# A change to a kernel

A Trainium2 kernel in raw Bass for eight cores. Each change is traced through the code before it is run; then its result is given, and at the end why.

## The inputs

From the reference program:

~~~python
kernel_name = 'mk_seq_postln_d1_jaxref_r4_db0c2b'
~~~

The reference program's inputs, by name, type and shape, before any split over the cores:

~~~text
L0_attn_hidden_states: float32 [2, 2048, 512]
L0_attn_Wq: float32 [512, 512]
L0_attn_bq: float32 [512]
L0_attn_Wk: float32 [256, 512]
L0_attn_bk: float32 [256]
L0_attn_Wv: float32 [256, 512]
L0_attn_bv: float32 [256]
L0_attn_Wo: float32 [512, 512]
L0_attn_bo: float32 [512]
L0_attn_rand_matrix: float32 [16, 32]
L0_ffn_gate_W_packed: int32 [4096, 256]
L0_ffn_gate_scales: float32 [4096, 16]
L0_ffn_up_W_packed: int32 [4096, 256]
L0_ffn_up_scales: float32 [4096, 16]
L0_ffn_down_W_packed: int32 [512, 2048]
L0_ffn_down_scales: float32 [512, 128]
~~~

## The kernel

This version passes the check below. Parts that the changes do not touch are left out, as marked.

~~~python
from contextlib import ExitStack
import concourse.bass as bass
from concourse import mybir
ALU = mybir.AluOpType
ACT = mybir.ActivationFunctionType
AX = mybir.AxisListType
F32 = mybir.dt.float32
F16 = mybir.dt.float16
I32 = mybir.dt.int32
U16 = mybir.dt.uint16
P = 128
CORES = 8
HID = 512
# ... lines 14 to 16 left out
D = HID // HEADS
E = D // 2
BATCH = 2
SEQ = 2048
TOKENS = BATCH * SEQ
MLP = 4096
TB = TOKENS // CORES
QUARTERS = SEQ // TB
TT = TB // P
KT = HID // P
KVW = KV_HEADS * D
QKV = HID + 2 * KVW
HALF_HEADS = HEADS // 2
HALF_ROWS = TB // 2
QK_JOBS = (KVW + HID) // P
JOBS_OF = (range(0, 4), range(4, 6))
NORM_HEADS = KV_HEADS + HEADS
# ... lines 34 to 38 left out
UC = 512
UNIT_KINDS = (("hidden", 0), ("hidden", 1), ("hidden", 2), ("down", 0), ("hidden", 3), ("down", 1))
UPC = len(UNIT_KINDS)
ALL_UNITS = CHUNKS * UPC
UW = 2 * UC
# ... lines 44 to 52 stand in the diff
G_SCALE = X1_SCALE * FFN_SCALE
FP4_BITS = 2.0 ** 14
LN_EPS = 1e-5
NORM_EPS = 1e-6
TWO_PI = 6.283185307179586
HALF_TURN = 3.1415925
ROUND = 1.5 * 2.0 ** 23
GELU_C = 0.7978845608028654
GELU_A = 0.044715
# ... lines 62 to 65 left out
C_SIGN = C_ONES4 + 4
C_BIAS = C_SIGN + 1
C_END = C_BIAS + QK_JOBS
BOTH = ((0, HALF_ROWS), (HALF_ROWS, TB))
STEPS = ([(0, lo, hi) for lo, hi in BOTH] + [(c, 0, TB) for c in range(1, CHUNKS - 1)] +
         [(CHUNKS - 1, lo, hi) for lo, hi in BOTH])
TURNS = [(c, nt, lo, hi) for c, lo, hi in STEPS for nt in range(NT)]
# ... lines 73 to 76 left out
    return max(t for t, (c, _, lo, hi) in enumerate(TURNS) if c == chunk and (row is None or lo <= row < hi))
# ... lines 78 to 81 left out
class Own:
    def __init__(self, eng, sem):
        self.eng, self.sem, self.n = eng, sem, 0
# ... lines 85 to 87 left out
    def wait(self, but=0):
        self.eng.wait_ge(self.sem, self.n - but)
    def done(self, ins):
        self.tick(ins)
        self.wait()
def build(nc, xblk, x_rows, wqkv_d, wo_d, r_d, consts_d, bv_d, bo_d, table_d, codes_d, scales_d, out):
    with ExitStack() as ctx:
        def sb(name, cols, dt=F32):
            return ctx.enter_context(nc.sbuf_tensor(name, [P, cols], dt))
        def sem(name):
            return ctx.enter_context(nc.semaphore(name))
        def carve(t, off, cols, dt=F32):
            size = 2 if t.dtype == F16 else 4
            nbytes = cols * (2 if dt in (F16, U16) else 4)
            v = t[:, off // size:(off + nbytes) // size]
            return v if t.dtype == dt else v.bitcast(dt)
        WCOLS = QKV // 2
        PART = KT * WCOLS
        ZA = sb("zone_a", HALF_HEADS * KV_HEADS * TT * D)
        ZB = sb("zone_b", QK_JOBS * 3 * TB)
        ZC = sb("zone_c", 2 * 2 * PART, F16)
# ... lines 109 to 128 stand in the diff
        MISC = sb("misc", sum(n for _, n in misc_cols))
        part_of, at = {}, 0
        for name, n in misc_cols:
            part_of[name] = MISC[:, at:at + n]
            at += n
        cst, bv, bo, stat = (part_of[n] for n in ("cst", "bv", "bo", "stat"))
        biases, scratch, turns = (part_of[n] for n in ("biases", "scratch", "turns"))
        rdir = part_of["rdir"]
        norms = part_of["norms"].rearrange("p (t n) -> p t n", t=TT)
        score = part_of["score"].rearrange("p (u n) -> p u n", u=UNITS)
# ... lines 139 to 148 stand in the diff
        weights = [W0[:, :], carve(ZA, 0, WBUF, F16), carve(ZB, 0, WBUF, F16)]
        wqkv = ZC[:, :].rearrange("p (c h k n) -> p c h k n", c=2, h=2, k=KT)
        zbuf = carve(ZC, 0, 2 * TB).rearrange("p (b n) -> p b n", b=2)
        gelu = carve(ZC, 8 * TB, 2 * TB).rearrange("p (b n) -> p b n", b=2)
        inter32 = carve(ZC, 16 * TB, 2 * TB).rearrange("p (b n) -> p b n", b=2)
# ... lines 154 to 168 stand in the diff
            base = ((u % UPC) * 2 + half) * UW
            return weights[(u // UPC) % 3][:, base:base + UW]
        def hidden_weight(c, m, kt, half, nt):
            base = (kt % 2) * UC + (kt // 2 * 2 + m) * P
# ... lines 173 to 175 left out
        def two(t, n, cols):
            return t[:, (n % 2) * cols:(n % 2 + 1) * cols]
        def by_nibble(v):
            return v.rearrange("p (n c) -> p n c", n=2)
        bank = [ctx.enter_context(nc.psum_tensor(f"bank{b}", [P, 512], F32))[:, :] for b in range(8)]
        job, value_bank, norm_bank = bank[0:4] + bank[2:4], bank[4:6], bank[6]
        feat = (bank[0:2], bank[7:8])
        row_bank = bank[4:8]
        gate, up, down = bank[0:2], bank[2:4], bank[4:8]
        x_loaded = [sem(f"x_loaded_{k}") for k in range(KT)]
# ... lines 186 to 202 stand in the diff
        feat_ready, feat_used = sem("feat_ready"), sem("feat_used")
        ang_ready = sem("ang_ready")
        dif_ready, dif_ready_pool, dif_used = sem("dif_ready"), sem("dif_ready_pool"), sem("dif_used")
        sin_ready, sin2_ready = sem("sin_ready"), sem("sin2_ready")
# ... lines 207 to 213 stand in the diff
        weight_hi, weight_lo = sem("weight_hi"), sem("weight_lo")
        gate_ready, up_ready = sem("gate_ready"), sem("up_ready")
        gate_squared, z_ready, tanh_ready = sem("gate_squared"), sem("z_ready"), sem("tanh_ready")
        inter_ready, inter_hi, inter_lo = sem("inter_ready"), sem("inter_hi"), sem("inter_lo")
        down_ready = sem("down_ready")
        out_ready, out_written = sem("out_ready"), sem("out_written")
        own_sem, own_dq_sem = sem("vector_own"), sem("vector_own_dequant")
        block = ctx.enter_context(nc.Block())
# ... lines 222 to 231 stand in the diff
            eng.wait_ge(score_ready, half * TT + tt + 1)
            eng.wait_ge(value_used, tt // 2 + 1)
            shape = [P, HALF_HEADS // 2, KV_HEADS, D]
            lo = quarter * (HALF_HEADS // 2)
            hi = lo + HALF_HEADS // 2
            own_nc.tensor_tensor(
                prod[half][:, lo:hi, :, tt, :],
                score[:, half * TT + tt, :].rearrange("p (h g) -> p h g", g=KV_HEADS)[:, lo:hi, :].unsqueeze(3)
                .to_broadcast(shape),
                val[:, tt, :].rearrange("p (g d) -> p g d", d=D).unsqueeze(1).to_broadcast(shape),
                ALU.mult).then_inc(done, 1)
        def difference(eng, own_nc, u, done):
            half, tt = divmod(u, TT)
            eng.wait_ge(ang_ready, tt // 2 + 1 if half == 0 else 3)
            ge(eng, dif_used, u - 3)
            first = KV_HEADS * E if half == 0 else 0
            shape = [P, HALF_HEADS, KV_HEADS, E]
            own_nc.tensor_tensor(
                dif[:, u % 4, :].rearrange("p (h g e) -> p h g e", h=HALF_HEADS, g=KV_HEADS),
                ang[half][:, tt, first:first + HALF_HEADS * E].rearrange("p (h e) -> p h e", e=E).unsqueeze(2)
# ... lines 252 to 259 stand in the diff
            order = [n for step, n in (POOL_ORDER if pool else VECTOR_ORDER) if step == "product"]
            return max(i + 1 for i, n in enumerate(order) if n < below)
        @block.sync
        def _(sp):
            def load_weights(c, k):
                sp.dma_start(wraw[:, c, k, :], wqkv_d[c, k]).then_inc(wraw_loaded[c][k], 16)
            for k in range(KT):
                sp.dma_start(xs[:, k, :], xblk[:, k * TB:(k + 1) * TB]).then_inc(x_loaded[k], 16)
                load_weights(0, k)
            sp.dma_start(cst, consts_d).then_inc(constants_loaded, 16)
            sp.dma_start(rdir, r_d).then_inc(constants_loaded, 16)
            sp.dma_start(TAB[:, :], table_d).then_inc(table_loaded, 16)
            for k in range(KT):
                load_weights(1, k)
            sp.dma_start(bv, bv_d.partition_broadcast(P)).then_inc(biases_loaded, 16)
            sp.dma_start(bo, bo_d.partition_broadcast(P)).then_inc(biases_loaded, 16)
            def load_unit(u):
                ge(sp, c16_ready, u - 1)
                sp.dma_start(two(CODES, u, UC), codes_d[u]).then_inc(codes_loaded[u % 2], 16)
                ge(sp, w32_ready, u - 1)
# ... lines 280 to 290 stand in the diff
                sp.dma_start(out[rt * P:(rt + 1) * P, :], rows[:, rt, :]).then_inc(out_written, 16)
            sp.wait_ge(out_written, 16 * TT)
        @block.gpsimd
        def _(pool):
# ... lines 295 to 305 stand in the diff
                                        ALU.subtract).then_inc(weight_lo, 1)
            def inter_low(t):
                _, nt, lo, hi = TURNS[t]
                pool.wait_ge(inter_hi, t + 1)
                nc.gpsimd.tensor_tensor(inter[:, nt, 1, lo:hi], inter32[:, t % 2, lo:hi], inter[:, nt, 0, lo:hi],
# ... lines 311 to 318 stand in the diff
            for t in range(LAST):
                for step, n in POOL_EARLY.get(t, ()):
                    steps[step](n)
                for u in units_of_turn(t)[:1]:
                    weight_low(u)
                inter_low(t)
                for u in units_of_turn(t)[1:]:
                    weight_low(u)
        @block.scalar
        def _(act):
            def weights_high(c, k):
                act.wait_ge(wraw_loaded[c][k], 16)
                nc.scalar.activation(wqkv[:, c, 0, k, :], wraw[:, c, k, :], ACT.Copy, scale=W_SCALE).then_inc(wqkv_hi, 1)
# ... lines 332 to 340 stand in the diff
                nc.scalar.activation(norms[:, :, heads],
                                     norm_bank[:, 0:TT * NORM_HEADS].rearrange("p (t n) -> p t n", t=TT)[:, :, heads],
                                     ACT.Sqrt).then_inc(norm_ready, 1)
            def sine(u):
                if u in POOL_DIFFERENCES:
                    act.wait_ge(dif_ready_pool, differences_by(True, u + 1))
                else:
                    act.wait_ge(dif_ready, differences_by(False, u + 1))
                nc.scalar.activation(dif[:, u % 4, :], dif[:, u % 4, :], ACT.Sin, scale=HALF_TURN).then_inc(sin_ready, 1)
                act.wait_ge(sin_ready, u + 1)
                nc.scalar.activation(dif[:, u % 4, :], dif[:, u % 4, :], ACT.Square).then_inc(sin2_ready, 1)
            def rescore(u):
# ... lines 353 to 368 stand in the diff
                                     ACT.Copy, scale=X1_SCALE).then_inc(x1_hi, 1)
            def narrow(u):
                act.wait_ge(codes_loaded[u % 2], 16 * (u // 2 + 1))
                ge(act, w32_ready, u - 1)
                nc.scalar.activation(two(C16, u, UC),
                                     two(CODES, u, UC).bitcast(U16).rearrange("p (n two) -> p n two", two=2)[:, :, 0],
                                     ACT.Copy).then_inc(c16_ready, 1)
            def weight_high(u):
# ... lines 377 to 385 left out
                nc.scalar.activation(unit_weights(u, 0), two(W32, u, UW), ACT.Copy).then_inc(weight_hi, 1)
            def gate_square(t):
                _, _, lo, hi = TURNS[t]
                act.wait_ge(gate_ready, t + 1)
                ge(act, inter_ready, t - 1)
                nc.scalar.activation(zbuf[:, t % 2, lo:hi], gate[t % 2][:, lo:hi], ACT.Square,
                                     scale=GELU_A ** 0.5 / G_SCALE).then_inc(gate_squared, 1)
            def tanh(t):
                _, _, lo, hi = TURNS[t]
                act.wait_ge(z_ready, t + 1)
                nc.scalar.activation(zbuf[:, t % 2, lo:hi], zbuf[:, t % 2, lo:hi], ACT.Tanh,
                                     scale=GELU_C / G_SCALE).then_inc(tanh_ready, 1)
            def inter_high(t):
                _, nt, lo, hi = TURNS[t]
                act.wait_ge(inter_ready, t + 1)
                ge(act, down_ready, downs_before(t - NT + 1))
                nc.scalar.activation(inter[:, nt, 0, lo:hi], inter32[:, t % 2, lo:hi], ACT.Copy).then_inc(inter_hi, 1)
            for k in range(KT):
# ... lines 404 to 412 stand in the diff
                for step, n in SCALAR_EARLY.get(t, ()):
                    steps[step](n)
                for u in units_of_turn(t):
                    narrow(u)
                gate_square(t)
                for u in units_of_turn(t - 1):
                    weight_high(u)
                tanh(t)
                for step, n in SCALAR_BETWEEN.get(t, ()):
                    steps[step](n)
                inter_high(t)
        @block.vector
        def _(dve):
            own = Own(dve, own_sem)
            own_dq = Own(dve, own_dq_sem)
            def weights_low(c, k):
                dve.wait_ge(wqkv_hi, c * KT + k + 1)
                nc.vector.scalar_tensor_tensor(wqkv[:, c, 1, k, :], wraw[:, c, k, :], W_SCALE, wqkv[:, c, 0, k, :],
                                               ALU.mult, ALU.subtract).then_inc(wqkv_lo, 1)
# ... lines 432 to 450 stand in the diff
                dve.wait_ge(squared, k + 1)
                for c in range(2):
                    last = nc.vector.scalar_tensor_tensor(ring32[k][:, c * TB:(c + 1) * TB], job[k], biases[:, k:k + 1],
# ... lines 454 to 459 stand in the diff
                    bv.unsqueeze(1).to_broadcast([P, 2, KVW]), ALU.mult, ALU.add).then_inc(value_used, 1)
# ... lines 461 to 467 stand in the diff
                bank_ = feat[half][n % 2]
                count = tiles.stop - tiles.start
# ... lines 470 to 473 left out
                own.done(nc.vector.tensor_tensor(
                    mine.rearrange("p (t h e) -> p t h e", t=count, e=E),
                    bank_.rearrange("p (t h e) -> p t h e", t=count, e=E),
                    norms[:, tiles, heads].unsqueeze(3).to_broadcast([P, count, heads.stop - heads.start, E]), ALU.mult))
                own.done(nc.vector.tensor_scalar(turns, mine, ROUND, None, ALU.add))
                nc.vector.scalar_tensor_tensor(mine, turns, ROUND, mine, ALU.subtract, ALU.subtract).then_inc(ang_ready, 1)
                dve.wait_ge(ang_ready, n + 1)
            def scores(u):
# ... lines 482 to 492 stand in the diff
                of_pair = lambda base: stat[:, base + pair.start:base + pair.stop]
                y, t, v4 = of_pair(36), of_pair(40), of_pair(32)
                own.done(nc.vector.tensor_scalar(v4, var, LN_EPS, 4.0, ALU.add, ALU.mult))
                own.tick(nc.vector.tensor_scalar(t.bitcast(I32), v4.bitcast(I32), 1, None, ALU.logical_shift_right))
                own.tick(nc.vector.tensor_scalar(of_pair(44), var, LN_EPS, 16.0, ALU.add, ALU.mult))
                own.wait(but=1)
                own.tick(nc.vector.tensor_scalar(y.bitcast(I32), t.bitcast(I32), -1.0, RSQRT_SEED, ALU.mult, ALU.add))
                own.tick(nc.vector.tensor_scalar(of_pair(48), var, LN_EPS, 64.0, ALU.add, ALU.mult))
                own.wait()
                for v in (48, 44, 32):
                    for rt in pair:
                        y, t = stat[:, 36 + rt:37 + rt], stat[:, 40 + rt:41 + rt]
                        if v != 48:
                            own.wait(but=1)
                        own.tick(nc.vector.tensor_scalar(t, y, y, stat[:, v + rt:v + rt + 1], ALU.mult, ALU.mult))
                    for rt in pair:
                        y, t = stat[:, 36 + rt:37 + rt], stat[:, 40 + rt:41 + rt]
                        own.wait(but=1)
                        own.tick(nc.vector.scalar_tensor_tensor(y, t, -3.0, y, ALU.add, ALU.mult))
            def moments(rt, psum, scale):
                own.done(nc.vector.scalar_tensor_tensor(rows[:, rt, :], psum, scale, rows[:, rt, :], ALU.mult, ALU.add))
                own.done(nc.vector.bn_stats(stat[:, 6 * rt:6 * rt + 6], rows[:, rt, :]))
                nc.vector.memset(scratch, 0.0)
                own.done(nc.vector.bn_aggr(stat[:, 24 + 2 * rt:26 + 2 * rt], stat[:, 6 * rt:6 * rt + 6]))
            def standardise(rt):
# ... lines 518 to 527 stand in the diff
                    own.wait(but=1 - rt % 2)
                    standardise(rt).then_inc(x1_ready, 1)
            def second_moments(half):
                pair = (2 * half, 2 * half + 1)
                for rt in pair:
                    t = last_turn(CHUNKS - 1, rt * P)
                    dve.wait_ge(down_ready, downs_before(t) + rt - TURNS[t][2] // P + 1)
                    own.tick(nc.vector.scalar_tensor_tensor(rows[:, rt, :], down[rt], 1.0 / (INTER_SCALE * FFN_SCALE),
                                                            rows[:, rt, :], ALU.mult, ALU.add))
                for rt in pair:
                    own.wait(but=1)
                    own.tick(nc.vector.bn_stats(stat[:, 6 * rt:6 * rt + 6], rows[:, rt, :]))
                for rt in pair:
                    own.wait(but=1)
                    own.tick(nc.vector.bn_aggr(stat[:, 24 + 2 * rt:26 + 2 * rt], stat[:, 6 * rt:6 * rt + 6]))
                own.wait()
            def second_norm(half):
                inverse_root(half)
                for rt in (2 * half, 2 * half + 1):
                    own.wait(but=1 - rt % 2)
                    standardise(rt).then_inc(out_ready, 1)
            def keep_low(rt):
                dve.wait_ge(x1_hi, rt + 1)
                nc.vector.scalar_tensor_tensor(
                    xt[:, 1, :, rt * P:(rt + 1) * P], row_bank[rt].rearrange("p (k n) -> p k n", k=KT), X1_SCALE,
                    xt[:, 0, :, rt * P:(rt + 1) * P], ALU.mult, ALU.subtract).then_inc(x1_lo, 1)
            def decode(u):
                dve.wait_ge(c16_ready, u + 1)
                ge(dve, w32_ready, u - 1)
                bits = two(BITS, u, UW)
                for nib in range(2):
                    shift = 9 - 4 * nib
                    cols = slice(nib * UC, (nib + 1) * UC)
                    own_dq.tick(nc.vector.tensor_scalar(bits[:, cols], two(C16, u, UC), shift, 0x0E00,
                                                        ALU.logical_shift_left, ALU.bitwise_and))
                    own_dq.tick(nc.vector.tensor_scalar(SIGN[:, cols], two(C16, u, UC), shift + 3, 0x8000,
# ... lines 564 to 566 left out
            def rescale(u):
                own_dq.wait()
                dve.wait_ge(scales_loaded[u % 2], 16 * (u // 2 + 1))
                ge(dve, weight_lo, u - 1)
                nc.vector.scalar_tensor_tensor(
                    by_nibble(two(W32, u, UW)), by_nibble(two(BITS, u, UW).bitcast(F16)), FP4_BITS * FFN_SCALE,
                    two(SCL, u, UC).unsqueeze(1).to_broadcast([P, 2, UC]), ALU.mult, ALU.mult).then_inc(w32_ready, 1)
            def dequantise(u):
                decode(u)
                rescale(u)
# ... lines 577 to 586 stand in the diff
            for t in range(LAST):
                for step, n in VECTOR_EARLY.get(t, ()):
                    steps[step](n)
                _, _, lo, hi = TURNS[t]
# ... lines 591 to 593 left out
                nc.vector.scalar_tensor_tensor(zbuf[:, b, lo:hi], zbuf[:, b, lo:hi], 1.0, gate[b][:, lo:hi],
                                               ALU.add, ALU.mult).then_inc(z_ready, 1)
# ... lines 596 to 598 left out
                own.done(nc.vector.scalar_tensor_tensor(gelu[:, b, lo:hi], zbuf[:, b, lo:hi], 1.0, gate[b][:, lo:hi],
                                                        ALU.add, ALU.mult))
                dve.wait_ge(up_ready, t + 1)
                ge(dve, inter_lo, t - 1)
                nc.vector.scalar_tensor_tensor(inter32[:, b, lo:hi], up[b][:, lo:hi], 0.5 * INTER_SCALE / G_SCALE ** 2,
                                               gelu[:, b, lo:hi], ALU.mult, ALU.mult).then_inc(inter_ready, 1)
# ... lines 605 to 611 left out
        def _(pe):
# ... lines 613 to 620 left out
            def project_heads(part):
                if part == 1:
                    pe.wait_ge(rotated, len(JOBS_OF[0]))
                for kt in range(KT):
                    pe.wait_ge(x_lo, kt + 1)
                    pe.wait_ge(wqkv_lo, part * KT + kt + 1)
                    for k in JOBS_OF[part]:
                        col = (k - JOBS_OF[part].start) * P
                        for a, b in HALVES:
                            last = nc.tensor.matmul(job[k], wqkv[:, part, a, kt, col:col + P], xt[:, b, kt, :],
                                                    start=(kt == 0 and a + b == 0), stop=(kt == KT - 1 and a == 1))
                        if kt == KT - 1:
                            last.then_inc(job_ready, 1)
            def project_values(pair):
                if pair == 0:
                    pe.wait_ge(wqkv_lo, 2 * KT)
                for t in range(2):
                    tile = (2 * pair + t) * P
                    for kt in range(KT):
                        for a, b in HALVES:
                            last = nc.tensor.matmul(value_bank[pair][:, t * KVW:(t + 1) * KVW], xt[:, a, kt, tile:tile + P],
                                                    wqkv[:, 1, b, kt, WCOLS - KVW:],
                                                    start=(kt == 0 and a + b == 0), stop=(kt == KT - 1 and a == 1))
                last.then_inc(value_ready, 1)
            def sum_squares(half):
                for s in JOBS_OF[half]:
                    pe.wait_ge(squared, s + 1)
                    for tt in range(TT):
                        at = tt * NORM_HEADS + 4 * s
                        last = nc.tensor.matmul(norm_bank[:, at:at + 4], squares[:, s, tt * P:(tt + 1) * P],
                                                cst[:, C_ONES4:C_ONES4 + 4], start=True, stop=True)
                last.then_inc(norm_summed, 1)
# ... lines 653 to 670 stand in the diff
                if rt == 0:
                    pe.wait_ge(value_used, 2)
                if rt == 2:
                    pe.wait_ge(norm_ready, 2)
                ge(pe, prod_ready, products_by(False, (rt + 1) * TT))
                ge(pe, prod_ready_pool, products_by(True, (rt + 1) * TT))
                for h in range(KT):
                    for g in range(KV_HEADS):
                        last = nc.tensor.matmul(
                            row_bank[rt].rearrange("p (k h j) -> p k h j", k=KT, h=KT)[:, :, h, :],
                            prod[half][:, quarter * KT + h, g, :, :].rearrange("p t d -> p (t d)"), ident,
                            start=(g == 0), stop=(g == KV_HEADS - 1))
# ... lines 683 to 698 stand in the diff
                for kt in range(KT):
                    lo = (kt // 2) * 2 * P + kt % 2
                    last = nc.tensor.transpose(row_bank[rt][:, kt * P:(kt + 1) * P], rows[:, rt, lo:lo + 2 * P - 1:2], ident)
                last.then_inc(tr_ready, 1)
            def hidden(ps, m, t):
                c, nt, lo, hi = TURNS[t]
                for kt in range(KT):
                    for a, h in HALVES:
                        last = nc.tensor.matmul(ps[:, lo:hi], hidden_weight(c, m, kt, a, nt), xt[:, h, kt, lo:hi],
                                                start=(kt == 0 and a + h == 0), stop=(kt == KT - 1 and a == 1))
                return last
            def down_product(t):
# ... lines 711 to 713 left out
                for rt in range(lo // P, hi // P):
                    for a, h in HALVES:
                        last = nc.tensor.matmul(down[rt], inter[:, nt, a, rt * P:(rt + 1) * P], down_weight(c, nt, h),
                                                start=(c == 0 and nt == 0 and a + h == 0),
                                                stop=(c == CHUNKS - 1 and nt == NT - 1 and a == 1))
                    last.then_inc(down_ready, 1)
            steps = {"warm": warm_up, "keep_warm": keep_warm, "heads": project_heads, "values": project_values, "norms": sum_squares,
                     "directions": directions, "sum": sum_heads, "project_o": project_o, "turn_x1": turn_x1}
            for step, n in TENSOR_ORDER:
                steps[step](n)
            for t in range(LAST):
                for step, n in TENSOR_EARLY.get(t, ()):
                    steps[step](n)
# ... lines 727 to 730 left out
                ge(pe, inter_ready, t - 1)
                hidden(gate[t % 2], 0, t).then_inc(gate_ready, 1)
                hidden(up[t % 2], 1, t).then_inc(up_ready, 1)
                for step, n in TENSOR_BETWEEN.get(t, ()):
                    steps[step](n)
                if t >= 2:
# ... lines 737 to 769 stand in the diff
TENSOR_ORDER = ([("warm", 0), ("heads", 0), ("norms", 0), ("values", 0)] + [("directions", n) for n in range(TT)] +
                [("heads", 1), ("values", 1), ("norms", 1), ("keep_warm", 13)] +
                [("directions", n) for n in range(TT, 2 * TT)] +
                [("sum", 0), ("sum", 1), ("project_o", 0), ("project_o", 1), ("sum", 2), ("turn_x1", 0), ("turn_x1", 1),
                 ("sum", 3), ("project_o", 2)])
# ... lines 775 to 778 left out
for _turn in range(LAST):
    _next = FIRST_UNITS + sum(len(v) for v in UNIT_PLAN.values())
    _count = 0 if _turn < 4 else 1 if _turn < 2 * NT or _turn % 2 else 2
    UNIT_PLAN[_turn] = tuple(range(_next, min(_next + _count, ALL_UNITS)))
ROW_SHAPE = (BATCH, TT, HEADS // TT, QUARTERS, SEQ // HEADS // QUARTERS, HID)
def by_token(a):
    n = a.shape[-1]
    return a.reshape(-1, TB // 16, 4, TT, n).transpose(0, 3, 2, 1, 4).reshape(-1, TB, n)
# ... lines 787 to 799 left out
def kernel(**inputs):
# ... lines 801 to 808 left out
    rt = a["attn_rand_matrix"].T
    rdir = np.zeros((P, 2, 4 * E), np.float32)
# ... lines 811 to 813 left out
    x_rows = x.reshape(ROW_SHAPE).transpose(0, 3, 1, 2, 4, 5).reshape(CORES, TT, P, HID)
    wqkv = np.concatenate([a["attn_Wk"], a["attn_Wq"], a["attn_Wv"]])
    wqkv = wqkv.T.reshape(KT, P, 2, QKV // 2).transpose(2, 0, 1, 3)
    wo = a["attn_Wo"].T.reshape(KT, P, HID).transpose(1, 0, 2).reshape(P, KT * HID)
# ... lines 818 to 850 left out
~~~

## The check

Each version is built for the chip and then run in the instruction-level simulator with its race detector on. The run must end, and the outputs must be finite and agree with the reference within bounds. A version can fail by a data race, a semaphore race, a deadlock, NaN or inf, wrong values, a read of memory that it has not written, or a refusal by the build. The simulator fills memory that was never written with NaN and refuses most reads of bytes that still belong to an earlier tile.

## Change 1, to the kernel above

~~~diff
--- before.py
+++ after.py
@@ -44,9 +44,6 @@
 WBUF = UPC * 2 * UW
 HALVES = ((0, 0), (0, 1), (1, 0))
 W_SCALE = 256.0
-R_SCALE = 64.0
-O_SCALE = 64.0
-BO_SCALE = 128.0
 X1_SCALE = 1024.0
 FFN_SCALE = 256.0
 INTER_SCALE = 0.25
@@ -109,20 +106,18 @@
         ZD = sb("zone_d", 4 * HALF_HEADS * KV_HEADS * E)
         W0 = sb("weights_0", WBUF, F16)
         XT = sb("x_transposed", 2 * KT * TB, F16)
-        WO = sb("wo_halves", 2 * KT * HID, F16)
+        WO = sb("wo_rows", KT * HID)
         XROWS = sb("rows", TT * HID)
         TAB = sb("rotary_table", 2 * TB)
         ANG = sb("angles", TT * NORM_HEADS * E)
         V = sb("values", TT * KVW)
-        OT = sb("o_transposed", 2 * 2 * KT * P, F16)
+        OT = sb("o_transposed", 2 * KT * P)
         CODES = sb("code_ring", 2 * UC, I32)
         SCL = sb("scale_ring", 2 * UC)
         C16 = sb("codes16", 2 * UC, U16)
         BITS = sb("fp4_bits", 2 * UW, U16)
         SIGN = sb("fp4_sign", UW, U16)
         W32 = sb("weights32", 2 * UW)
-        R16 = sb("directions_halves", 2 * 2 * 4 * E, F16)
-        BOH = sb("bo_halves", 2 * HID + P, F16)
         misc_cols = (("cst", C_END), ("rdir", 2 * 4 * E), ("bv", KVW), ("bo", HID), ("norms", TT * NORM_HEADS),
                      ("score", UNITS * HALF_HEADS * KV_HEADS), ("stat", 56), ("biases", QK_JOBS), ("scratch", 1),
                      ("turns", 2 * FIRST_HEADS * E))
@@ -139,10 +134,8 @@
         ident = cst[:, C_IDENT:C_IDENT + P]
         wraw = carve(ZA, 0, 2 * PART).rearrange("p (c k n) -> p c k n", c=2, k=KT)
         xs = carve(ZA, 8 * PART, KT * TB).rearrange("p (k n) -> p k n", k=KT)
-        woraw = XROWS[:, :]
         ring32 = ([carve(ZA, at, 2 * TB) for at in (0, 8 * TB, 8 * PART, 8 * PART + 8 * TB)] +
                   [carve(ZC, at, 2 * TB) for at in (0, 8 * TB)])
-        ring = carve(ZB, 0, QK_JOBS * 4 * TB, F16).rearrange("p (s h c n) -> p s h c n", s=QK_JOBS, h=2, c=2)
         squares = carve(ZB, QK_JOBS * 8 * TB, QK_JOBS * TB).rearrange("p (s n) -> p s n", s=QK_JOBS)
         prod = [carve(z, 0, HALF_HEADS * KV_HEADS * TT * D).rearrange("p (h g t d) -> p h g t d", h=HALF_HEADS,
                                                                     g=KV_HEADS, t=TT) for z in (ZA, ZB)]
@@ -154,15 +147,14 @@
         dif = ZD[:, :].rearrange("p (u n) -> p u n", u=4)
         inter = carve(ZD, 0, NT * 2 * TB, F16).rearrange("p (s h n) -> p s h n", s=NT, h=2)
         xt = XT[:, :].rearrange("p (h k n) -> p h k n", h=2, k=KT)
-        wo = WO[:, :].rearrange("p (h k n) -> p h k n", h=2, k=KT)
+        wo = WO[:, :].rearrange("p (k n) -> p k n", k=KT)
         rows = XROWS[:, :].rearrange("p (t n) -> p t n", t=TT)
         tab = TAB[:, :].rearrange("p (c n) -> p c n", c=2)
         first_angles = TT * FIRST_HEADS * E
         ang = [ANG[:, 0:first_angles].rearrange("p (t n) -> p t n", t=TT),
                ANG[:, first_angles:].rearrange("p (t n) -> p t n", t=TT)]
         val = V[:, :].rearrange("p (t n) -> p t n", t=TT)
-        ot = OT[:, :].rearrange("p (b s k n) -> p b s k n", b=2, s=2, k=KT)
-        r16 = R16[:, :].rearrange("p (h c n) -> p h c n", h=2, c=2)
+        ot = OT[:, :].rearrange("p (b n) -> p b n", b=2)
         def head_slice(half):
             return slice(0, FIRST_HEADS) if half == 0 else slice(FIRST_HEADS, NORM_HEADS)
         def unit_weights(u, half):
@@ -186,17 +178,14 @@
         wraw_loaded = [[sem(f"wraw_loaded_{c}_{k}") for k in range(KT)] for c in range(2)]
         constants_loaded, table_loaded = sem("constants_loaded"), sem("table_loaded")
         biases_loaded = sem("out_biases_loaded")
-        woraw_loaded, rows_loaded = sem("woraw_loaded"), sem("rows_loaded")
+        wo_loaded, rows_loaded, rows_biased = sem("wo_loaded"), sem("rows_loaded"), sem("rows_biased")
         codes_loaded = [sem(f"codes_loaded_{b}") for b in range(2)]
         scales_loaded = [sem(f"scales_loaded_{b}") for b in range(2)]
         zeroed = sem("zeroed")
         x_hi, x_lo = sem("x_hi"), sem("x_lo")
         wqkv_hi, wqkv_lo = sem("wqkv_hi"), sem("wqkv_lo")
-        wo_hi, wo_scaled, wo_lo = sem("wo_hi"), sem("wo_scaled"), sem("wo_lo")
-        prepared, directions_hi, directions_lo = sem("prepared"), sem("directions_hi"), sem("directions_lo")
-        bo_hi, bo_lo = sem("bo_hi"), sem("bo_lo")
+        prepared = sem("prepared")
         job_ready, rotated = sem("job_ready"), sem("rotated")
-        ring_hi, ring_lo, ring_lo_pool = sem("ring_hi"), sem("ring_lo"), sem("ring_lo_pool")
         value_ready, value_used = sem("value_ready"), sem("value_used")
         squared = sem("squared")
         norm_summed, norm_ready, norm_used = sem("norm_summed"), sem("norm_ready"), sem("norm_inverted")
@@ -207,7 +196,7 @@
         score_ready = sem("score_ready")
         prod_ready, prod_ready_pool = sem("prod_ready"), sem("prod_ready_pool")
         sum_ready = sem("sum_ready")
-        ot_hi, ot_lo = sem("ot_hi"), sem("ot_lo")
+        ot_ready = sem("ot_ready")
         att_ready, x1_ready, tr_ready = sem("att_ready"), sem("x1_ready"), sem("tr_ready")
         x1_hi, x1_lo = sem("x1_hi"), sem("x1_lo")
         c16_ready, w32_ready = sem("c16_ready"), sem("w32_ready")
@@ -222,10 +211,6 @@
         def ge(eng, semaphore, value):
             if value > 0:
                 eng.wait_ge(semaphore, value)
-        def ring_low(eng, own_nc, k, done):
-            eng.wait_ge(ring_hi, k + 1)
-            own_nc.tensor_tensor(ring[:, k, 1, :, :].rearrange("p c n -> p (c n)"), ring32[k],
-                                 ring[:, k, 0, :, :].rearrange("p c n -> p (c n)"), ALU.subtract).then_inc(done, 1)
         def products(eng, own_nc, n, done):
             rt, tt = divmod(n, TT)
             half, quarter = divmod(rt, 2)
@@ -252,8 +237,6 @@
                 .to_broadcast(shape),
                 ang[0][:, tt, 0:KV_HEADS * E].rearrange("p (g e) -> p g e", e=E).unsqueeze(1).to_broadcast(shape),
                 ALU.subtract).then_inc(done, 1)
-        def low_rings(jobs, by_pool):
-            return sum(1 for k in range(jobs) if (k in POOL_RINGS) == by_pool)
         def differences_by(pool, below):
             return sum(1 for u in range(below) if (u in POOL_DIFFERENCES) == pool)
         def products_by(pool, below):
@@ -280,11 +263,9 @@
                 sp.dma_start(two(SCL, u, UC), scales_d[u]).then_inc(scales_loaded[u % 2], 16)
             load_unit(0)
             load_unit(1)
-            sp.dma_start(woraw, wo_d).then_inc(woraw_loaded, 16)
+            sp.dma_start(WO[:, :], wo_d).then_inc(wo_loaded, 16)
+            sp.dma_start(rows, x_rows.rearrange("t p n -> p t n")).then_inc(rows_loaded, 16)
             for u in range(2, ALL_UNITS):
-                if u == 2:
-                    sp.wait_ge(wo_lo, 2)
-                    sp.dma_start(rows, x_rows.rearrange("t p n -> p t n")).then_inc(rows_loaded, 16)
                 load_unit(u)
             for rt in range(TT):
                 sp.wait_ge(out_ready, rt + 1)
@@ -295,11 +276,11 @@
             def x_low(k):
                 pool.wait_ge(x_hi, k + 1)
                 nc.gpsimd.tensor_tensor(xt[:, 1, k, :], xs[:, k, :], xt[:, 0, k, :], ALU.subtract).then_inc(x_lo, 1)
-            def wo_low(half):
-                pool.wait_ge(wo_scaled, 1)
-                cols = slice(half * KT * HID // 2, (half + 1) * KT * HID // 2)
-                nc.gpsimd.tensor_tensor(WO[:, KT * HID:][:, cols], woraw[:, cols], WO[:, cols],
-                                        ALU.subtract).then_inc(wo_lo, 1)
+            def rows_bias(rt):
+                if rt == 0:
+                    pool.wait_ge(biases_loaded, 16 * 2)
+                    pool.wait_ge(rows_loaded, 16)
+                nc.gpsimd.tensor_tensor(rows[:, rt, :], rows[:, rt, :], bo, ALU.add).then_inc(rows_biased, 1)
             def weight_low(u):
                 pool.wait_ge(weight_hi, u + 1)
                 nc.gpsimd.tensor_tensor(unit_weights(u, 1), two(W32, u, UW), unit_weights(u, 0),
@@ -311,8 +292,7 @@
                                         ALU.subtract).then_inc(inter_lo, 1)
             for k in range(KT):
                 x_low(k)
-            steps = {"dif": lambda u: difference(pool, nc.gpsimd, u, dif_ready_pool), "wlo": weight_low, "wo_low": wo_low,
-                     "ring_low": lambda k: ring_low(pool, nc.gpsimd, k, ring_lo_pool),
+            steps = {"dif": lambda u: difference(pool, nc.gpsimd, u, dif_ready_pool), "wlo": weight_low, "rows_bias": rows_bias,
                      "product": lambda n: products(pool, nc.gpsimd, n, prod_ready_pool)}
             for step, n in POOL_ORDER:
                 steps[step](n)
@@ -332,9 +312,6 @@
             def square(k):
                 act.wait_ge(job_ready, k + 1)
                 nc.scalar.activation(squares[:, k, :], job[k], ACT.Square, bias=biases[:, k:k + 1]).then_inc(squared, 1)
-            def ring_high(k):
-                act.wait_ge(rotated, k + 1)
-                nc.scalar.activation(ring[:, k, 0, :, :].rearrange("p c n -> p (c n)"), ring32[k], ACT.Copy).then_inc(ring_hi, 1)
             def root(half):
                 act.wait_ge(norm_summed, half + 1)
                 heads = head_slice(half)
@@ -353,16 +330,10 @@
                 act.wait_ge(dif_used, u + 1)
                 nc.scalar.activation(score[:, u, :], score[:, u, :], ACT.Copy, bias=float(GROUP * E / D),
                                      scale=-2.0 * GROUP / D).then_inc(score_ready, 1)
-            def wo_high(_):
-                act.wait_ge(woraw_loaded, 16)
-                nc.scalar.activation(WO[:, 0:KT * HID], woraw, ACT.Copy, scale=W_SCALE).then_inc(wo_hi, 1)
-                act.wait_ge(wo_hi, 1)
-                nc.scalar.activation(woraw, woraw, ACT.Copy, scale=W_SCALE).then_inc(wo_scaled, 1)
-            def turned_high(rt):
+            def turned(rt):
                 act.wait_ge(sum_ready, rt + 1)
                 ge(act, att_ready, rt - 1)
-                nc.scalar.activation(ot[:, rt % 2, 0, :, :].rearrange("p k n -> p (k n)"), row_bank[rt], ACT.Copy,
-                                     scale=O_SCALE).then_inc(ot_hi, 1)
+                nc.scalar.activation(ot[:, rt % 2, :], row_bank[rt], ACT.Copy).then_inc(ot_ready, 1)
             def keep_high(rt):
                 act.wait_ge(tr_ready, rt + 1)
                 nc.scalar.activation(xt[:, 0, :, rt * P:(rt + 1) * P], row_bank[rt].rearrange("p (k n) -> p k n", k=KT),
@@ -404,9 +375,9 @@
                 act.wait_ge(x_loaded[k], 16)
                 nc.scalar.activation(xt[:, 0, k, :], xs[:, k, :], ACT.Copy).then_inc(x_hi, 1)
                 weights_high(0, k)
-            steps = {"square": square, "ring_high": ring_high, "root": root, "sine": sine, "rescore": rescore, "wo_high": wo_high,
-                     "turned_high": turned_high, "keep_high": keep_high, "narrow": narrow, "whi": weight_high,
-                     "weights_high": lambda k: weights_high(1, k), "prepared": lambda _: act.wait_ge(prepared, 1)}
+            steps = {"square": square, "root": root, "sine": sine, "rescore": rescore, "turned": turned,
+                     "keep_high": keep_high, "narrow": narrow, "whi": weight_high,
+                     "weights_high": lambda k: weights_high(1, k), "prepared": lambda _: act.wait_ge(prepared, 2)}
             for step, n in SCALAR_ORDER:
                 steps[step](n)
             for t in range(LAST):
@@ -432,19 +403,9 @@
             def prepare(_):
                 dve.wait_ge(constants_loaded, 16 * 2)
                 nc.vector.tensor_scalar(biases, cst[:, C_BIAS:C_END], W_SCALE, None, ALU.mult).then_inc(prepared, 1)
-                own.done(nc.vector.tensor_scalar(rdir[:, 4 * E:], rdir[:, 4 * E:], cst[:, C_SIGN:C_SIGN + 1], None, ALU.mult))
-                nc.vector.tensor_scalar(R16[:, 0:8 * E], rdir, R_SCALE, None, ALU.mult).then_inc(directions_hi, 1)
-                dve.wait_ge(directions_hi, 1)
-                nc.vector.scalar_tensor_tensor(R16[:, 8 * E:], rdir, R_SCALE, R16[:, 0:8 * E],
-                                               ALU.mult, ALU.subtract).then_inc(directions_lo, 1)
-                dve.wait_ge(prepared, 1)
-            def out_bias(_):
-                dve.wait_ge(biases_loaded, 16 * 2)
-                nc.vector.memset(BOH[0:1, 2 * HID:], O_SCALE * W_SCALE / BO_SCALE)
-                nc.vector.tensor_scalar(BOH[0:1, 0:HID], bo[0:1, :], BO_SCALE, None, ALU.mult).then_inc(bo_hi, 1)
-                dve.wait_ge(bo_hi, 1)
-                nc.vector.scalar_tensor_tensor(BOH[0:1, HID:2 * HID], bo[0:1, :], BO_SCALE, BOH[0:1, 0:HID],
-                                               ALU.mult, ALU.subtract).then_inc(bo_lo, 1)
+                nc.vector.tensor_scalar(rdir[:, 4 * E:], rdir[:, 4 * E:], cst[:, C_SIGN:C_SIGN + 1], None,
+                                        ALU.mult).then_inc(prepared, 1)
+                dve.wait_ge(prepared, 2)
             def rotate(k):
                 if k == 0:
                     dve.wait_ge(table_loaded, 16)
@@ -454,6 +415,8 @@
                                                           tab[:, c, :], ALU.add, ALU.mult)
                 last.then_inc(rotated, 1)
             def value(pair):
+                if pair == 0:
+                    dve.wait_ge(biases_loaded, 16 * 2)
                 dve.wait_ge(value_ready, pair + 1)
                 nc.vector.scalar_tensor_tensor(
                     val[:, 2 * pair:2 * pair + 2, :], value_bank[pair].rearrange("p (t n) -> p t n", t=2), 1.0 / W_SCALE,
@@ -461,7 +424,7 @@
             def norm_inverse(half):
                 dve.wait_ge(norm_ready, half + 1)
                 r = norms[:, :, head_slice(half)]
-                own.done(nc.vector.tensor_scalar(r, r, NORM_EPS * W_SCALE, TWO_PI * R_SCALE, ALU.max, ALU.mult))
+                own.done(nc.vector.tensor_scalar(r, r, NORM_EPS * W_SCALE, TWO_PI, ALU.max, ALU.mult))
                 nc.vector.reciprocal(r, r).then_inc(norm_used, 1)
             def normalise(n):
                 half, tiles = (0, slice(2 * n, 2 * n + 2)) if n < 2 else (1, slice(0, TT))
@@ -482,11 +445,6 @@
                 dve.wait_ge(sin2_ready, u + 1)
                 nc.vector.tensor_reduce(score[:, u, :], dif[:, u % 4, :].rearrange("p (n e) -> p n e", e=E),
                                         AX.X, ALU.add).then_inc(dif_used, 1)
-            def turned_low(rt):
-                dve.wait_ge(ot_hi, rt + 1)
-                nc.vector.scalar_tensor_tensor(ot[:, rt % 2, 1, :, :].rearrange("p k n -> p (k n)"), row_bank[rt], O_SCALE,
-                                               ot[:, rt % 2, 0, :, :].rearrange("p k n -> p (k n)"),
-                                               ALU.mult, ALU.subtract).then_inc(ot_lo, 1)
             def inverse_root(half):
                 pair = range(2 * half, 2 * half + 2)
                 var = stat[:, 24:32].rearrange("p (t two) -> p t two", two=2)[:, pair.start:pair.stop, 1]
@@ -518,10 +476,9 @@
                 return nc.vector.tensor_scalar(rows[:, rt, :], rows[:, rt, :], stat[:, 24 + 2 * rt:25 + 2 * rt],
                                                stat[:, 36 + rt:37 + rt], ALU.subtract, ALU.mult)
             def add_attention(rt):
-                if rt == 0:
-                    dve.wait_ge(rows_loaded, 16)
+                dve.wait_ge(rows_biased, rt + 1)
                 dve.wait_ge(att_ready, rt + 1)
-                moments(rt, row_bank[rt], 1.0 / (O_SCALE * W_SCALE))
+                moments(rt, row_bank[rt], 1.0)
             def first_norm(half):
                 inverse_root(half)
                 for rt in (2 * half, 2 * half + 1):
@@ -577,10 +534,9 @@
             nc.vector.memset(W0[:, 0:TB], 0.0).then_inc(zeroed, 1)
             steps = {"rotate": rotate, "value": value, "norm_inverse": norm_inverse, "norm": normalise, "scores": scores,
                      "product": lambda n: products(dve, nc.vector, n, prod_ready), "prepare": prepare,
-                     "dif": lambda u: difference(dve, nc.vector, u, dif_ready), "out_bias": out_bias,
-                     "ring_low": lambda k: ring_low(dve, nc.vector, k, ring_lo),
+                     "dif": lambda u: difference(dve, nc.vector, u, dif_ready),
                      "weights_low_0": lambda k: weights_low(0, k), "weights_low_1": lambda k: weights_low(1, k),
-                     "turned_low": turned_low, "add": add_attention, "ln": first_norm,
+                     "add": add_attention, "ln": first_norm,
                      "keep_low": keep_low, "dq": dequantise, "ln2_moments": second_moments, "ln2": second_norm}
             for step, n in VECTOR_ORDER:
                 steps[step](n)
@@ -653,18 +609,16 @@
             def directions(n):
                 half, tt = divmod(n, TT)
                 if tt == 0:
-                    pe.wait_ge(directions_lo, 1)
-                    ge(pe, ring_lo, low_rings(JOBS_OF[half].stop, False))
-                    ge(pe, ring_lo_pool, low_rings(JOBS_OF[half].stop, True))
+                    pe.wait_ge(prepared, 2)
+                    pe.wait_ge(rotated, JOBS_OF[half].stop)
                 width = 4 * E * len(JOBS_OF[half])
                 per_bank = 512 // width
                 for s in JOBS_OF[half]:
                     at = (tt % per_bank) * width + (s - JOBS_OF[half].start) * 4 * E
                     for c in range(2):
-                        for a, b in HALVES:
-                            last = nc.tensor.matmul(feat[half][tt // per_bank][:, at:at + 4 * E],
-                                                    ring[:, s, a, c, tt * P:(tt + 1) * P], r16[:, b, c, :],
-                                                    start=(c == 0 and a + b == 0), stop=(c == 1 and a == 1))
+                        last = nc.tensor.matmul(feat[half][tt // per_bank][:, at:at + 4 * E],
+                                                ring32[s][:, c * TB + tt * P:c * TB + (tt + 1) * P],
+                                                rdir[:, c * 4 * E:(c + 1) * 4 * E], start=c == 0, stop=c == 1)
                 last.then_inc(feat_ready, 1)
             def sum_heads(rt):
                 half, quarter = divmod(rt, 2)
@@ -683,16 +637,11 @@
                 last.then_inc(sum_ready, 1)
             def project_o(rt):
                 if rt == 0:
-                    pe.wait_ge(wo_lo, 2)
-                    pe.wait_ge(bo_lo, 1)
-                pe.wait_ge(ot_lo, rt + 1)
+                    pe.wait_ge(wo_loaded, 16)
+                pe.wait_ge(ot_ready, rt + 1)
                 for kt in range(KT):
-                    for a, h in HALVES:
-                        nc.tensor.matmul(row_bank[rt], ot[:, rt % 2, a, kt, :], wo[:, h, kt, :],
-                                         start=(kt == 0 and a + h == 0), stop=False)
-                for half in range(2):
-                    last = nc.tensor.matmul(row_bank[rt], BOH[0:1, 2 * HID:], BOH[0:1, half * HID:(half + 1) * HID],
-                                            start=False, stop=half == 1)
+                    last = nc.tensor.matmul(row_bank[rt], ot[:, rt % 2, kt * P:(kt + 1) * P], wo[:, kt, :],
+                                            start=kt == 0, stop=kt == KT - 1)
                 last.then_inc(att_ready, 1)
             def turn_x1(rt):
                 pe.wait_ge(x1_ready, rt + 1)
@@ -737,33 +686,29 @@
                     down_product(t - 2)
             down_product(LAST - 2)
             down_product(LAST - 1)
-POOL_RINGS = (0, 1, 4)
 POOL_DIFFERENCES = (1, 2, 3, 4, 5, 6)
-POOL_ORDER = [("ring_low", 0), ("ring_low", 1), ("dif", 1), ("dif", 2), ("dif", 3), ("product", 0), ("product", 1),
-              ("ring_low", 4), ("product", 6), ("wo_low", 0), ("dif", 4), ("dif", 5), ("dif", 6), ("wo_low", 1),
+POOL_ORDER = [("dif", 1), ("dif", 2), ("dif", 3), ("product", 0), ("product", 1),
+              ("product", 6), ("rows_bias", 0), ("rows_bias", 1), ("dif", 4), ("dif", 5), ("dif", 6), ("rows_bias", 2), ("rows_bias", 3),
               ("product", 8), ("product", 12), ("product", 9), ("product", 10), ("product", 13), ("product", 14),
               ("product", 15), ("wlo", 0), ("wlo", 1), ("wlo", 2), ("wlo", 3), ("wlo", 4)]
 POOL_EARLY = {1: [("wlo", 5)]}
 SCALAR_ORDER = ([("weights_high", k) for k in range(KT)] + [("prepared", 0)] +
-                [("square", 0), ("square", 1), ("square", 2), ("ring_high", 0), ("square", 3), ("ring_high", 1),
-                 ("ring_high", 2), ("ring_high", 3), ("root", 0), ("wo_high", 0), ("sine", 0), ("sine", 1),
+                [("square", 0), ("square", 1), ("square", 2), ("square", 3), ("root", 0), ("sine", 0), ("sine", 1),
                  ("rescore", 0), ("square", 4), ("square", 5), ("sine", 2), ("rescore", 1), ("sine", 3),
-                 ("rescore", 2), ("ring_high", 4), ("ring_high", 5), ("rescore", 3), ("root", 1), ("narrow", 0),
-                 ("narrow", 1), ("sine", 4), ("turned_high", 0), ("sine", 5), ("rescore", 4), ("sine", 6), ("sine", 7),
-                 ("rescore", 5), ("turned_high", 1), ("rescore", 6), ("rescore", 7), ("whi", 0), ("narrow", 2),
-                 ("whi", 1), ("narrow", 3), ("keep_high", 0), ("keep_high", 1), ("turned_high", 2), ("whi", 2),
-                 ("narrow", 4), ("turned_high", 3), ("whi", 3), ("narrow", 5), ("whi", 4)])
+                 ("rescore", 2), ("rescore", 3), ("root", 1), ("narrow", 0),
+                 ("narrow", 1), ("sine", 4), ("turned", 0), ("sine", 5), ("rescore", 4), ("sine", 6), ("sine", 7),
+                 ("rescore", 5), ("turned", 1), ("rescore", 6), ("rescore", 7), ("whi", 0), ("narrow", 2),
+                 ("whi", 1), ("narrow", 3), ("keep_high", 0), ("keep_high", 1), ("turned", 2), ("whi", 2),
+                 ("narrow", 4), ("turned", 3), ("whi", 3), ("narrow", 5), ("whi", 4)])
 SCALAR_EARLY = {1: [("whi", 5)]}
 SCALAR_BETWEEN = {2: [("keep_high", 2), ("keep_high", 3)]}
 VECTOR_ORDER = ([("weights_low_0", k) for k in range(KT)] + [("prepare", 0)] + [("weights_low_1", k) for k in range(KT)] +
                 [("rotate", k) for k in range(4)] +
-                [("ring_low", 2), ("ring_low", 3), ("norm_inverse", 0), ("out_bias", 0), ("norm", 0), ("dif", 0), ("norm", 1),
+                [("norm_inverse", 0), ("norm", 0), ("dif", 0), ("norm", 1),
                  ("value", 0), ("scores", 0), ("scores", 1), ("rotate", 4), ("rotate", 5), ("scores", 2), ("value", 1),
-                 ("scores", 3), ("product", 2), ("ring_low", 5), ("product", 3), ("norm_inverse", 1), ("norm", 2),
-                 ("product", 4), ("product", 5), ("product", 7), ("dif", 7), ("scores", 4), ("turned_low", 0),
-                 ("dq", 0), ("scores", 5), ("scores", 6), ("scores", 7), ("turned_low", 1), ("product", 11), ("dq", 1),
-                 ("add", 0), ("add", 1), ("ln", 0), ("dq", 2), ("keep_low", 0), ("keep_low", 1), ("turned_low", 2),
-                 ("dq", 3), ("turned_low", 3), ("dq", 4), ("dq", 5)])
+                 ("scores", 3), ("product", 2), ("product", 3), ("norm_inverse", 1), ("norm", 2),
+                 ("product", 4), ("product", 5), ("product", 7), ("dif", 7), ("scores", 4), ("dq", 0), ("scores", 5), ("scores", 6), ("scores", 7), ("product", 11), ("dq", 1),
+                 ("add", 0), ("add", 1), ("ln", 0), ("dq", 2), ("keep_low", 0), ("keep_low", 1), ("dq", 3), ("dq", 4), ("dq", 5)])
 VECTOR_EARLY = {0: [("add", 2)], 1: [("add", 3)], 2: [("ln", 1)],
                 3: [("keep_low", 2), ("keep_low", 3)], LAST - 1: [("ln2_moments", 0)],
                 LAST: [("ln2", 0), ("ln2_moments", 1), ("ln2", 1)]}
~~~

### Trace

1. The diff, in order.
   - `R_SCALE`, `O_SCALE` and `BO_SCALE` go.
   - `WO` and `OT` become F32; `R16` and `BOH` go.
   - `woraw` and the fp16 `ring` in ZB go. The views `wo` and `ot` are reshaped.
   - Semaphores: `wo_loaded`, `rows_biased` and `ot_ready` come in; the hi/lo pairs go.
   - Sync loads WO directly and `rows` early.
   - Pool: `rows_bias` replaces `wo_low` and `ring_low`.
   - ACT: `turned` replaces `turned_high`; `ring_high` and `wo_high` go; "prepared" waits for 2.
   - DVE: `prepare` shrinks, `out_bias`, `ring_low` and `turned_low` go, `value` gains a bias wait, and the scales in `norm_inverse` and `add_attention` change.
   - PE: `directions` reads `ring32` and `rdir`; `project_o` reads F32 `ot` and `wo`.
   - The order tables lose the matching steps.

2. Sizes. `QK_JOBS` is 6 from `JOBS_OF`, so KVW is 256 and QKV is 1024; `prod` is indexed by `quarter * KT + h`, so HALF_HEADS is 8, D is 32, E is 16 and KV_HEADS is 8. `WO` goes from 4096 fp16 to 2048 fp32, 8192 B both ways. `OT` goes from 2048 fp16 to 1024 fp32, 4096 B both ways. Two tensors disappear. Space does not grow.

3. `ring32` lives longer now. Its slots are ZA bytes 0, 4096, 16384 and 20480, and ZC bytes 0 and 4096, each 4096 B long. `prod[0]` covers all 32768 B of ZA. Can a product overwrite `ring32[0..3]` while PE still reads it for tiles 2 and 3?
   - Pool `product 0` waits `score_ready` 1 and `value_used` 1. By data alone, `score_ready` 1 needs only `ang_ready` 1, hence tiles 0 and 1.
   - `value_used` 1 comes from `value(0)`, which VECTOR_ORDER places after `("norm", 1)`. `normalise(1)` multiplies `feat[0][1]`, tiles 2 and 3, and ends with `dve.wait_ge(ang_ready, 2)`.
   - Its feature wait is in lines left out; those lines are unchanged, and normalise reads the bank that directions 2 and 3 write. PE completes matmuls in order, so all four directions are finished. The `value_used` wait closes this.

4. The ZC slots. wqkv c=0 takes 2*4096 = 8192 B, exactly slots 4 and 5. `rotate(4)` waits `squared` 5, which needs `job_ready` 5, a last matmul of part 1; PE has then finished part 0. Values read c=1, from byte 8192 up. `zbuf` reuses byte 0 in `gate_square(0)` behind `gate_ready` 1, a PE matmul after directions 4 to 7. No overlap is left unordered.

5. Does the wait in `directions` free the feature bank and cover its operands? `pe.wait_ge(rotated, JOBS_OF[half].stop)` gives 4, then 6. `rotated` increments on the second of two DVE writes in one strict FIFO, and `rotate(k)` itself waits `squared` k+1. So at 4, jobs 0 to 3 have been read by ACT and DVE, and banks 0 and 1 may be overwritten. Half 0 has width 256, two tiles per bank; half 1 has width 128, four tiles in bank 7. At tt=3 of half 0, s=3, `at` = 256+192 = 448, ending at 512. Each column group opens at c=0 and closes at c=1 before the next; the PSUM page of the Trainium skill says `first_mm` clears bits and not data, so finished neighbours survive.

6. `prepared`. One increment is on `biases`, one on the in-place `rdir` multiply, both DVE. ACT, DVE and PE all wait for 2, the total. Both operations follow `constants_loaded` 32, the sum of two DMAs. The sign is applied before PE reads `rdir`. It closes with the full counts.

7. Scales. `ring32` carries 256; the norm also carries 256, so features divided by norm leave only TWO_PI: `NORM_EPS * W_SCALE, TWO_PI` fits with `rdir` unscaled. Attention: `ot` and `wo` are unscaled, `moments(..., 1.0)` matches. `bo` is added once, on Pool, along natural output columns. The sum x + bo + attention is kept.

8. `value` reads `bv`. The removed `out_bias` had supplied the wait; `if pair == 0: dve.wait_ge(biases_loaded, 16 * 2)` replaces it before the first read. Every load of the two has landed at 32.

9. `rows_bias(0)` waits `biases_loaded` 32 and `rows_loaded` 16. Later ones follow on the Pool queue after those waits. The steps touch disjoint `rows[:, rt, :]`, so Q7 cores share no data between them. `add_attention(rt)` waits `rows_biased` rt+1: 1, 2, 3, 4. Could sync stall before loading rows? Only units 0 and 1 precede it, with `ge` values -1 and 0. XROWS has no other writer now that `woraw` is gone.

10. The O path. `turned(0)` waits `sum_ready` 1 and copies bank 4 to buffer 0; `project_o(0)` waits `ot_ready` 1 before overwriting bank 4. `turned(2)` reuses buffer 0 behind `att_ready` 1; `turned(3)` needs 2. The slice `kt * P` reaches 384..511, within 512. `wo[:, 3, :]` is 512 fp32 moving columns into one bank, within the TensorE page's limit. Stationary and moving are both fp32. PE waits `wo_loaded` 16. The accumulation runs start kt=0, stop kt=3.

11. Queue orders as a deadlock question.
    - First: DVE `norm 0`, `dif 0`, `norm 1`, `value 0`, `scores 0`; ACT `sine 0`, `sine 1`, `rescore 0`, `square 4`; DVE `rotate 4` comes after `scores 1`, whose sine is issued before `square 4`. Consistent.
    - Middle: DVE `product 3` needs `score_ready` 4; ACT does `rescore 3` before `root 1`, while DVE does `scores 3` before it. Pool `dif 4` follows two bias adds that need only DMAs. ACT `turned 0` needs PE `sum 0`: products 0 and 1 from Pool, 2 and 3 from DVE, all before any dependence on `sine 5`.
    - Last: ACT `turned 3` needs `sum 3`, behind `turn_x1 1`, behind `ln 0`, which precedes `dq 2`. `dq 5` needs `narrow 5` and `wlo 3`, after `turned 3`. `whi 4` needs `dq 4`, whose `narrow 4` precedes `turned 3`. No cycle.

12. Product counts. Pool's list is 0,1,6,8,12,9,10,13,14,15; below 12 the maximum position is 7, covering 8, 9 and 10. DVE's list is 2,3,4,5,7,11, so 11 gives 6. Unchanged by the edit.

13. Leftover names. `low_rings`, `POOL_RINGS`, `ring`, `r16`, `BOH`, `turned_low` and `wo_lo` have no printed use left, and every step in the new orders is in its dictionary. The lines left out cannot be checked for stale names.

14. Weighing. The riskiest new access is PE's longer read of `ring32[0..3]` in ZA against Pool's `product 0`; `eng.wait_ge(value_used, tt // 2 + 1)`, with `value 0` after `norm 1`, closes it. Counts, scales, banks and operands agree, so the forecast is a pass.

Verdict before the run: it passes the check (chance of passing: 88 in 100).

### Result

The version passed the check. It also gave the right result on a Trainium2 chip.

## Why change 1 passed

A near version failed with a data race:

~~~text
RaceCondition: Single-core race (core 0)
READ(misc) without proper synchronization with prior op WRITE(misc) that updates out_biases_loaded to 16, but this READ only waited on out_biases_loaded >= 0. The prior op is SDMA packets on HWDGE queue of SP (qSPDynamicHW) engines 0,1,2,3,4,5,6,7,8,9,10,11,12,13,14,15 (#15 on engine 0).
Prior Instruction I-67 :  SP DMACopy out=[dt.float32@misc_set+267:[[2218, 128], [1, 256]]] in=[dt.float32@bv_set:[[0, 128], [1, 256]]] queue=qSPDynamicHW mode=Copy oob_is_err=True cce_op=AluOpType.bypass single_packet=False ant_dge_precooked=True  update:S[out_biases_loaded]+=16
[cut]
~~~

From that version to this one:

~~~diff
--- before.py
+++ after.py
@@ -416,4 +416,6 @@
                 last.then_inc(rotated, 1)
             def value(pair):
+                if pair == 0:
+                    dve.wait_ge(biases_loaded, 16 * 2)
                 dve.wait_ge(value_ready, pair + 1)
                 nc.vector.scalar_tensor_tensor(
~~~

The easiest thing to lose was the load wait for `bv`. The DVE step `value` reads `bv` as its added operand. In the kernel before the change, that step waited for `value_ready` but had no wait of its own for the bias load. `out_bias`, placed ahead of `("value", 0)` on the same queue, executed `dve.wait_ge(biases_loaded, 16 * 2)`. The change deletes `out_bias` and puts that same wait inside `value` for `pair == 0`. Pair 1 comes later on the DVE queue and is covered too.

The near version differs only by those two lines. Its message names a READ(misc) that "only waited on out_biases_loaded >= 0", after the DMA I-67 from `bv_set` to `misc_set+267`, 256 columns wide, which is `bv`. The printed part of the message does not name the reading instruction, but the DVE operation in `value` is the only printed reader of `bv`, and adding the wait there is the only difference in the version that passed. Pool's wait on the same semaphore in `rows_bias` holds only Pool.

The deciding rule is in the DMA page of the Trainium skill: a DMA's data has landed only at its full count. The message shows a read that waited for none of it. Two DMAs share this semaphore, so 32 covers both `bv` and `bo`.

The trace in hindsight. Step 8 decided it: it found that the removed `out_bias` had carried the wait, and quoted its replacement. Step 9 has one false statement: "XROWS has no other writer now that `woraw` is gone". `moments`, `standardise` and `second_moments` also write `rows`, which lie in XROWS. They come after the `rows_biased` waits, so the ordering stands. Step 3 rested partly on the left-out feature wait in `normalise`, and step 13 left stale names in unprinted lines open. The pass settles both doubts for the simulator, including the longer reads of `ring32` against `product 0`. The chip run gave the right result.

To carry over. When a change deletes a step from an in-order queue, list the DMA waits inside it and find which later steps on that queue still read the loaded bytes. A wait on the same semaphore in another engine's queue does not by itself cover them.
